# Cross-attention, ternary feed-forward and top-2 mixture-of-experts over 2048 tokens

A Trainium2 kernel in Tile, and a series of changes to it. Each change is traced through the code, then its result is given.

`load_prep` folds the attention weights into per-batch matrices in `W`, held as fp16 high and low parts that `PASSES` multiplies in three products. For each of four batches, `phase_a` does the attention, `phase_b` the quantized feed-forward, `phase_c` a linear layer, `phase_d` the normalization and top-2 routing, and `shared` the shared expert and the store of `X[b]` to `out`, while `expert` loads the routed weights into `W`. Routing builds a table that splits the 4096 token and expert pairs into at most `NBLK` = 39 blocks of 128 rows. Each block gathers rows of `xn_dram`, runs the gate, up and down matmuls with the block's expert `e`, and scatter-adds `y` into `out`, in a software pipeline of `gather`, `up` and `down`. Tiles come from tagged pools; a slot is released once every access to its tile has finished, and the scheduler places the semaphores.

## The inputs

The reference program's inputs, by name, type and shape:

~~~text
x: float32 [4, 512, 256]
ctx_1024: float32 [4, 64, 256]
L0_xattn_tab_g: float32 [256]
L0_xattn_tab_b: float32 [256]
L0_xattn_vid_g: float32 [256]
L0_xattn_vid_b: float32 [256]
L0_xattn_Wq: float32 [256, 768]
L0_xattn_Wk: float32 [256, 768]
L0_xattn_Wv: float32 [256, 768]
L0_xattn_q_g: float32 [768]
L0_xattn_q_b: float32 [768]
L0_xattn_k_g: float32 [768]
L0_xattn_k_b: float32 [768]
L0_xattn_Wo: float32 [768, 256]
L0_xattn_bo: float32 [256]
L0_ffn_w_gate: float32 [1024, 256]
L0_ffn_w_up: float32 [1024, 256]
L0_ffn_w_down: float32 [256, 1024]
L1_xattn_W: float32 [256, 512]
L1_xattn_b: float32 [256]
L1_ffn_Wr: float32 [256, 8]
L1_ffn_Wg: float32 [8, 256, 512]
L1_ffn_Wu: float32 [8, 256, 512]
L1_ffn_Wd: float32 [8, 512, 256]
L1_ffn_Sg: float32 [256, 512]
L1_ffn_Su: float32 [256, 512]
L1_ffn_Sd: float32 [512, 256]
~~~

## The kernel

This version passes the check below.

~~~python
from contextlib import ExitStack
import concourse.bass as bass
import concourse.tile as tile
from concourse import mybir
from concourse._compat import with_exitstack
from concourse.masks import make_identity
F16 = mybir.dt.float16
F32 = mybir.dt.float32
F8 = mybir.dt.float8e4
I32 = mybir.dt.int32
AF = mybir.ActivationFunctionType
ALU = mybir.AluOpType
AX = mybir.AxisListType
PSUM = bass.MemoryType.PSUM
DRAM = bass.MemoryType.DRAM
P = 128
NB = 4
NT = 4
D = 256
H = 12
J = 64
INNER = H * J
NE = 8
DFF = 512
NTOK = NB * NT * P
NBLK = NTOK * 2 // P + NE - 1
NCOL = 40
ROW = D + 2
EPS = 1e-5
MAGIC = 12582912.0
PASSES = ((0, 0), (0, 1), (1, 0))
ESZ = 6144
@with_exitstack
def body(ctx: ExitStack, tc: tile.TileContext, a, out, dbg=None):
    nc = tc.nc
    v, s, g, pe = nc.vector, nc.scalar, nc.gpsimd, nc.tensor
    dma = nc.sync.dma_start
    cp = ctx.enter_context(tc.tile_pool(name="cp", bufs=1))
    stg = ctx.enter_context(tc.tile_pool(name="stg", bufs=3))
    pA = ctx.enter_context(tc.tile_pool(name="pA", bufs=2, space=PSUM))
    pB = ctx.enter_context(tc.tile_pool(name="pB", bufs=4, space=PSUM))
    dr = ctx.enter_context(tc.tile_pool(name="dr", bufs=1, space=DRAM))
    cnt = [0]
    def psA(dt=F32, cols=1024):
        cnt[0] += 1
        return pA.tile([P, cols], dt, tag="A", name=f"psA{cnt[0]}")
    def psB(dt=F32, cols=512):
        cnt[0] += 1
        return pB.tile([P, cols], dt, tag="B", name=f"psB{cnt[0]}")
    def split(hi, lo, src, scale=1.0):
        s.activation(hi, src, AF.Copy, scale=scale)
        if scale == 1.0:
            v.tensor_tensor(lo, src, hi, ALU.subtract)
        else:
            v.scalar_tensor_tensor(lo, src, scale, hi, ALU.mult, ALU.subtract)
    W = cp.tile([P, NE, ESZ], F16, name="W")
    G = cp.tile([P, 2, 2, D], F16, name="G")
    ER = cp.tile([2, D], F16, name="ER")
    FGU = cp.tile([P, 2, 2, 1024], F8, name="FGU")
    FD = cp.tile([P, 8, D], F8, name="FD")
    SGU = cp.tile([P, 2, 2, 2, DFF], F16, name="SGU")
    SD = cp.tile([P, 4, 2, D], F16, name="SD")
    L1 = cp.tile([P, 2, 2, D], F16, name="L1")
    WR = cp.tile([P, 2, 2, NE], F16, name="WR")
    PR = cp.tile([36, D], F16, name="PR")
    idf = cp.tile([P, P], F32, name="idf")
    idh = cp.tile([P, P], F16, name="idh")
    onesf = cp.tile([P, P], F32, name="onesf")
    onesh = cp.tile([P, P], F16, name="onesh")
    tri = cp.tile([P, P], F16, name="tri")
    ind = cp.tile([36, NB], F16, name="ind")
    nh = cp.tile([P, 8], F32, name="nh")
    ph = cp.tile([P, 8], F32, name="ph")
    mcol = cp.tile([P, 1], F32, name="mcol")
    cc4 = cp.tile([P, 1], F32, name="cc4")
    mw = cp.tile([P, 3], F32, name="mw")
    RWd = dr.tile([NB, 5, INNER], F16, name="RWd")
    xn_dram = dr.tile([NTOK, ROW], F32, name="xn_dram")
    make_identity(nc, idf)
    v.tensor_copy(idh, idf)
    v.memset(onesf, 1.0)
    v.memset(onesh, 1.0)
    v.memset(nh, -0.5)
    v.memset(ph, 0.5)
    v.memset(mcol, MAGIC)
    g.affine_select(out=tri, in_=onesh, pattern=[[1, P]], compare_op=ALU.is_gt,
                    fill=0.0, base=0, channel_multiplier=-1)
    g.memset(ind, 0.0)
    for r0 in (0, 32):
        v.tensor_copy(ind[r0:r0 + 4], idh[0:4, 0:4])
    def pow_(o, i, e):
        g.tensor_tensor(o, i, e[:, :o.shape[1]], ALU.pow)
    def load_prep():
        with tc.tile_pool(name="pp", bufs=1) as pp:
            vec = pp.tile([32, P], F32, name="vec")
            r = 0
            for n, k in (("tab_g", 2), ("tab_b", 2), ("vid_g", 2), ("vid_b", 2),
                         ("q_g", 6), ("q_b", 6), ("k_g", 6), ("k_b", 6)):
                dma(out=vec[r:r + k, :], in_=a[f"L0_xattn_{n}"].rearrange("(k p) -> k p", p=P))
                r += k
            cx = pp.tile([P, 2, D], F32, name="cx")
            dma(out=cx, in_=a["ctx_1024"].rearrange("(t b) j d -> (b j) t d", t=2))
            raw = W[:, 0:2].rearrange("p e n -> p (e n)").bitcast(F32)
            wk, wq, wv = (raw[:, i * 1536:(i + 1) * 1536].rearrange("p (k n) -> p k n", k=2) for i in range(3))
            wo = raw[:, 4608:6144].rearrange("p (k n) -> p k n", k=6)
            wk2, wv2 = (W[:, 2, i * 3072:(i + 1) * 3072].rearrange("p (k l n) -> p k l n", k=2, l=2) for i in range(2))
            wo2 = W[:, 3, 0:3072].rearrange("p (k l n) -> p k l n", k=6, l=2)
            dma(out=wk, in_=a["L0_xattn_Wk"].rearrange("(k p) o -> p k o", p=P))
            dma(out=wq, in_=a["L0_xattn_Wq"].rearrange("(k p) o -> p k o", p=P))
            dma(out=wv, in_=a["L0_xattn_Wv"].rearrange("(k p) o -> p k o", p=P))
            dma(out=wo, in_=a["L0_xattn_Wo"].rearrange("(k p) o -> p k o", p=P))
            bo = pp.tile([64, D], F32, name="bo")
            dma(out=bo, in_=a["L0_xattn_bo"].partition_broadcast(64))
            pv = psB()
            pe.transpose(pv[:, :32], vec, idf[:32, :32])
            col = pp.tile([P, 32], F32, name="col")
            v.tensor_copy(col, pv[:, :32])
            tg, tb, vg, vb = (col[:, i:i + 2] for i in (0, 2, 4, 6))
            qg, qb, kg, kb = (col[:, i:i + 6] for i in (8, 14, 20, 26))
            st = pp.tile([P, 2, 6], F32, name="cst")
            mv = pp.tile([P, 2, 2], F32, name="cmv")
            for t in range(2):
                v.bn_stats(st[:, t], cx[:, t])
                v.bn_aggr(mv[:, t], st[:, t])
            cr = pp.tile([P, 2], F32, name="cr")
            v.tensor_scalar_add(cr, mv[:, :, 1], EPS)
            pow_(cr, cr, nh)
            kn = pp.tile([P, 2, D], F32, name="kn", tag="t2", bufs=2)
            for t in range(2):
                v.tensor_scalar(kn[:, t], cx[:, t], mv[:, t, 0:1], cr[:, t:t + 1], ALU.subtract, ALU.mult)
            pk = psB().rearrange("p (k n) -> p k n", k=2)
            for k in range(2):
                for t in range(2):
                    pe.transpose(pk[:, k, t * P:(t + 1) * P], kn[:, t, k * P:(k + 1) * P], idf)
            kvf = pp.tile([P, 2, D], F32, name="kvf", tag="t2", bufs=2)
            kvT = pp.tile([P, 2, 2, D], F16, name="kvT")
            for k in range(2):
                v.tensor_scalar(kvf[:, k], pk[:, k], tg[:, k:k + 1], tb[:, k:k + 1], ALU.mult, ALU.add)
                split(kvT[:, k, 0], kvT[:, k, 1], kvf[:, k])
            for k in range(2):
                split(wk2[:, k, 0], wk2[:, k, 1], wk[:, k], 16.0)
            kz = pp.tile([P, 2, INNER], F32, name="kz", tag="t6", bufs=2)
            for t in range(2):
                ps = psA()
                for o, n in ((0, 512), (512, 256)):
                    i = 0
                    for k in range(2):
                        for x_, w_ in PASSES:
                            pe.matmul(ps[:, o:o + n], lhsT=kvT[:, k, x_, t * P:(t + 1) * P],
                                      rhs=wk2[:, k, w_, o:o + n], start=i == 0, stop=i == 5)
                            i += 1
                kst = pp.tile([P, 2, 6], F32, name="kst", bufs=2)
                kmv = pp.tile([P, 2], F32, name="kmv", bufs=2)
                for c in range(2):
                    v.bn_stats(kst[:, c], ps[:, c * 384:(c + 1) * 384])
                v.bn_aggr(kmv, kst)
                kr = pp.tile([P, 2], F32, name="kr", bufs=2)
                v.tensor_scalar_add(kr[:, 0:1], kmv[:, 1:2], EPS * 256.0)
                pow_(kr[:, 0:1], kr[:, 0:1], nh)
                v.scalar_tensor_tensor(kr[:, 1:2], kmv[:, 0:1], -1.0, kr[:, 0:1], ALU.mult, ALU.mult)
                s.activation(kz[:, t], ps[:, :INNER], AF.Identity, scale=kr[:, 0:1], bias=kr[:, 1:2])
            kT = pp.tile([P, 6, D], F32, name="kT")
            kk = pp.tile([P, 6, 2, D], F16, name="kk")
            for c in range(6):
                ps = psB()
                for t in range(2):
                    pe.transpose(ps[:, t * P:(t + 1) * P], kz[:, t, c * P:(c + 1) * P], idf)
                v.tensor_scalar(kT[:, c], ps[:, :D], kg[:, c:c + 1], kb[:, c:c + 1], ALU.mult, ALU.add)
                s.activation(kk[:, c, 0], kT[:, c], AF.Copy, scale=qg[:, c:c + 1])
                v.scalar_tensor_tensor(kk[:, c, 1], kT[:, c], qg[:, c:c + 1], kk[:, c, 0], ALU.mult, ALU.subtract)
            nm = pp.tile([P, 2], F32, name="nm")
            v.tensor_reduce(nm, wq, AX.X, ALU.add)
            v.tensor_scalar_mul(nm, nm, -1.0 / INNER)
            wcg = pp.tile([P, 2, INNER], F32, name="wcg", tag="t6", bufs=2)
            for k in range(2):
                v.tensor_scalar_add(wq[:, k], wq[:, k], nm[:, k:k + 1])
                v.tensor_scalar_mul(wcg[:, k], wq[:, k], vg[:, k:k + 1])
            wcT = pp.tile([P, 6, 2, D], F16, name="wcT")
            for c in range(6):
                ps = psB()
                for k in range(2):
                    pe.transpose(ps[:, k * P:(k + 1) * P], wcg[:, k, c * P:(c + 1) * P], idf)
                split(wcT[:, c, 0], wcT[:, c, 1], ps[:, :D], 16.0)
            ps = psB()
            for c in range(6):
                for k in range(2):
                    pe.matmul(ps[:, c:c + 1], lhsT=wq[:, k, c * P:(c + 1) * P], rhs=vb[:, k:k + 1],
                              start=k == 0, stop=k == 1)
            cf = pp.tile([P, 6], F32, name="cf")
            v.tensor_copy(cf, ps[:, :6])
            c2 = pp.tile([P, 2, 6], F16, name="c2")
            split(c2[:, 0], c2[:, 1], cf)
            csq = pp.tile([P, 6], F32, name="csq")
            cs1 = pp.tile([P, 1], F32, name="cs1")
            v.tensor_tensor(csq, cf, cf, ALU.mult)
            v.tensor_reduce(cs1, csq, AX.X, ALU.add)
            ps = psB()
            pe.matmul(ps[:, 0:1], lhsT=onesf, rhs=cs1, start=True, stop=True)
            v.tensor_scalar_mul(cc4, ps[:, 0:1], 4.0)
            ps = psB()
            i = 0
            for c in range(6):
                for x_, w_ in PASSES:
                    pe.matmul(ps[0:1, :D], lhsT=c2[:, x_, c:c + 1], rhs=wcT[:, c, w_, :], start=i == 0, stop=i == 17)
                    i += 1
            elo = pp.tile([1, D], F16, name="elo")
            split(ER[0:1], elo, ps[0:1, :D], 0.5)
            dma(out=ER[1:2], in_=elo)
            for k in range(2):
                ps = psB()
                i = 0
                for c in range(6):
                    for x_, w_ in PASSES:
                        pe.matmul(ps[:, :D], lhsT=wcT[:, c, x_, k * P:(k + 1) * P], rhs=wcT[:, c, w_, :],
                                  start=i == 0, stop=i == 17)
                        i += 1
                split(G[:, k, 0], G[:, k, 1], ps[:, :D], 1.0 / 64)
            qc = pp.tile([P, 6, 2], F32, name="qc")
            v.tensor_scalar_mul(qc[:, :, 0], qb, 0.125)
            v.scalar_tensor_tensor(qc[:, :, 1], cf, 16.0, qg, ALU.mult, ALU.mult)
            rhi = pp.tile([2, NB, INNER], F16, name="rhi", tag="t6", bufs=2)
            rlo = pp.tile([2, NB, INNER], F16, name="rlo", tag="t6", bufs=2)
            for c, h in ((c, h) for c in range(0, 6, 2) for h in range(2)):
                ps = psB().rearrange("p (c n) -> p c n", c=2)
                hs = slice(h * 64, (h + 1) * 64)
                for c1 in range(2):
                    pe.matmul(ps[0:2, c1, :], lhsT=qc[hs, c + c1, :], rhs=kT[hs, c + c1, :], start=True, stop=True)
                for c1 in range(2):
                    src = ps[0:2, c1, :].rearrange("p (b j) -> p b j", b=NB)
                    hd = 2 * (c + c1) + h
                    split(rhi[:, :, hd * J:(hd + 1) * J], rlo[:, :, hd * J:(hd + 1) * J], src)
            rwv = RWd.rearrange("b r n -> r b n")
            dma(out=rwv[0:2], in_=rhi)
            dma(out=rwv[2:4], in_=rlo)
            dma(out=rwv[4:5], in_=rhi[0:1])
            mvw = W[:, 4:8, 0:3072].rearrange("p b (k l h j) -> p k l h b j", k=2, l=2, h=H)
            for c, h in ((c, h) for c in range(6) for h in range(2)):
                ps = psB().rearrange("p (k b j) -> p k b j", k=2, b=NB)
                hs = slice(h * 64, (h + 1) * 64)
                for k in range(2):
                    for i, (x_, w_) in enumerate(PASSES):
                        pe.matmul(ps[:, k], lhsT=wcT[hs, c, x_, k * P:(k + 1) * P], rhs=kk[hs, c, w_, :],
                                  start=i == 0, stop=i == 2)
                for k in range(2):
                    split(mvw[:, k, 0, 2 * c + h], mvw[:, k, 1, 2 * c + h], ps[:, k])
            for k in range(2):
                split(wv2[:, k, 0], wv2[:, k, 1], wv[:, k], 16.0)
            for c in range(0, 6, 2):
                split(wo2[:, c:c + 2, 0], wo2[:, c:c + 2, 1], wo[:, c:c + 2], 64.0)
            v.tensor_scalar_mul(bo, bo, 64.0)
            for c in range(6):
                vt = pp.tile([P, 2, NB, P], F16, name="vt", bufs=2)
                g.memset(vt, 0.0)
                ps = psB()
                i = 0
                for k in range(2):
                    for x_, w_ in PASSES:
                        pe.matmul(ps[:, :D], lhsT=wv2[:, k, x_, c * P:(c + 1) * P], rhs=kvT[:, k, w_, :],
                                  start=i == 0, stop=i == 5)
                        i += 1
                for h in range(2):
                    hs = slice(h * 64, (h + 1) * 64)
                    split(vt[hs, 0, :, hs], vt[hs, 1, :, hs],
                          ps[hs, :D].rearrange("p (b j) -> p b j", b=NB), 1.0 / 16)
                for b in range(NB):
                    ps = psB()
                    for i, (x_, w_) in enumerate(PASSES):
                        pe.matmul(ps[:, :D], lhsT=vt[:, x_, b, :], rhs=wo2[:, c, w_, :], start=i == 0, stop=i == 2)
                    dst = W[:, 4 + b, 3072:6144].rearrange("p (c l n) -> p c l n", c=6, l=2)
                    if c == 0:
                        v.tensor_tensor(ps[0:64, :D], ps[0:64, :D], bo, ALU.add)
                    split(dst[:, c, 0], dst[:, c, 1], ps[:, :D])
            lw = pp.tile([P, 2, 512], F32, name="lw", tag="t6", bufs=2)
            dma(out=lw, in_=a["L1_xattn_W"].rearrange("(e p) d -> p e d", p=P))
            lb = pp.tile([NB, D], F32, name="lb")
            dma(out=lb, in_=a["L1_xattn_b"].partition_broadcast(NB))
            w2T = pp.tile([P, 2, D], F32, name="w2T")
            for kc in range(4):
                ps = psB()
                for e in range(2):
                    pe.transpose(ps[:, e * P:(e + 1) * P], lw[:, e, kc * P:(kc + 1) * P], idf)
                if kc < 2:
                    split(L1[:, kc, 0], L1[:, kc, 1], ps[:, :D], 64.0)
                else:
                    v.tensor_copy(w2T[:, kc - 2], ps[:, :D])
            ib = pp.tile([P, 2], F32, name="ib")
            v.memset(ib, 0.0)
            v.memset(ib[0:64, 0:1], 1.0)
            v.memset(ib[64:128, 1:2], 1.0)
            ps = psB()
            for k in range(2):
                for t in range(2):
                    pe.matmul(ps[:, k * 4 + 2 * t:k * 4 + 2 * t + 2], lhsT=cx[:, t, k * P:(k + 1) * P], rhs=ib,
                              start=True, stop=True)
            csT = pp.tile([P, 2, NB], F32, name="csT")
            v.tensor_copy(csT.rearrange("p k b -> p (k b)"), ps[:, :8])
            ps = psB()
            for k in range(2):
                pe.matmul(ps[:NB, :D], lhsT=csT[:, k, :], rhs=w2T[:, k, :], start=k == 0, stop=k == 1)
            prf = pp.tile([NB, D], F32, name="prf")
            v.scalar_tensor_tensor(prf, lb, 64.0, ps[:NB, :D], ALU.mult, ALU.add)
            g.memset(PR, 0.0)
            s.copy(PR[0:4], prf)
            v.tensor_tensor(PR[32:36], prf, PR[0:4], ALU.subtract)
    load_prep()
    wk_ = ctx.enter_context(tc.tile_pool(name="wkp", bufs=2))
    def T(shape, dt, name, bufs=None):
        cnt[0] += 1
        name, bufs = {"qx": ("h2", 5), "qT": ("h2", 5), "hr": ("h2", 5), "hT": ("h2", 5), "ghT": ("h2", 5),
                      "hq": ("xn", 3), "xn": ("xn", 3), "xg": ("xT", 6), "jk": ("sg", 3), "y": ("X", 3),
                      "sg": ("sg", 3), "gxT": ("E", 2), "xT": ("xT", 6), "Pn": ("E", 2)}.get(name, (name, bufs))
        return wk_.tile(shape, dt, tag=name, name=f"{name}{cnt[0]}", bufs=bufs)
    X = {}
    xv = a["x"].rearrange("b (t p) d -> p b t d", p=P)
    def load_x(b):
        X[b] = T([P, NT, D], F32, "X", bufs=3)
        dma(out=X[b], in_=xv[:, b])
    for b in range(3):
        load_x(b)
    wrt = cp.tile([P, 2, NE], F32, name="wrt")
    dma(out=wrt, in_=a["L1_ffn_Wr"].rearrange("(k p) e -> p k e", p=P))
    split(WR[:, :, 0], WR[:, :, 1], wrt, 64.0)
    def stage(src, shape):
        for h in range(2):
            t = stg.tile([P, 512], F32, tag="stg", name=f"stg{cnt[0]}")
            cnt[0] += 1
            k = 512 // shape
            tv = t.rearrange("p (k n) -> p k n", n=shape)
            dma(out=tv, in_=src[h * k * P:(h + 1) * k * P].rearrange("(k p) n -> p k n", p=P))
            yield slice(h * k, (h + 1) * k), tv
    for gi, n in enumerate(("Sg", "Su")):
        for k, t in stage(a[f"L1_ffn_{n}"], DFF):
            split(SGU[:, k, 0, gi], SGU[:, k, 1, gi], t, 64.0)
    for k, t in stage(a["L1_ffn_Sd"], D):
        split(SD[:, k, 0], SD[:, k, 1], t, 64.0)
    def ffn_weights(wi, n):
        src = a[f"L0_ffn_{n}"]
        if wi < 2:
            src = src.rearrange("(h o p) k -> h p o k", h=4, p=P)
        else:
            src = src.rearrange("(o p) (q k) -> o q p k", p=P, q=2)
        def quarter(h):
            t = stg.tile([P, 512], F32, tag="stg", name=f"stg{cnt[0]}")
            cnt[0] += 1
            if wi < 2:
                dma(out=t.rearrange("p (o k) -> p o k", o=2), in_=src[h])
            else:
                dma(out=t, in_=src[h // 2, h % 2])
            return t
        am = T([P, 8], F32, "amw")
        for h in range(4):
            v.tensor_reduce(am[:, h:h + 1], quarter(h), AX.X, ALU.add, apply_absolute_value=True)
        ps = psB()
        for h in range(4):
            pe.matmul(ps[:, 0:1], lhsT=onesf, rhs=am[:, h:h + 1], start=h == 0, stop=h == 3)
        v.tensor_scalar(am[:, 4:5], ps[:, 0:1], 1.0 / (1024 * 256), 1e-5, ALU.mult, ALU.max)
        v.tensor_scalar_mul(mw[:, wi:wi + 1], am[:, 4:5], 1.0 / 127)
        v.reciprocal(am[:, 5:6], am[:, 4:5])
        for h in range(4):
            t = quarter(h)
            s.activation(t, t, AF.Identity, scale=am[:, 5:6], bias=mcol)
            q = T([P, 512], F16, "qw", bufs=1)
            v.tensor_scalar(q, t, -MAGIC, 1.0, ALU.add, ALU.min)
            pt = psB(F16, 512)
            if wi < 2:
                for k in range(2):
                    for o in range(2):
                        pe.transpose(pt[:, (k * 2 + o) * P:(k * 2 + o + 1) * P],
                                     q[:, o * D + k * P:o * D + (k + 1) * P], idh)
                v.tensor_scalar_max(FGU[:, :, wi, h * 256:(h + 1) * 256], pt.rearrange("p (k n) -> p k n", k=2), -1.0,
                                    saturate=False)
            else:
                o, kq = h // 2, h % 2
                for k in range(4):
                    pe.transpose(pt[:, k * P:(k + 1) * P], q[:, k * P:(k + 1) * P], idh)
                v.tensor_scalar_max(FD[:, kq * 4:kq * 4 + 4, o * P:(o + 1) * P],
                                    pt.rearrange("p (k n) -> p k n", k=4), -1.0, saturate=False)
    def expert(e):
        gu = W[:, e, 0:4096].rearrange("p (k l g n) -> p k l g n", k=2, l=2, g=2)
        for gi, n in enumerate(("Wg", "Wu")):
            for k, t in stage(a[f"L1_ffn_{n}"][e], DFF):
                split(gu[:, k, 0, gi], gu[:, k, 1, gi], t, 64.0)
        wd = W[:, e, 4096:6144].rearrange("p (k l n) -> p k l n", k=4, l=2)
        for k, t in stage(a["L1_ffn_Wd"][e], D):
            split(wd[:, k, 0], wd[:, k, 1], t, 64.0)
    def stats(b, tag):
        st = T([P, NT, 6], F32, "st")
        mv = T([P, NT, 2], F32, "mv")
        for t in range(NT):
            v.bn_stats(st[:, t], X[b][:, t])
            v.bn_aggr(mv[:, t], st[:, t])
        return mv
    def norm1(b):
        mv = stats(b, "n")
        r = T([P, NT], F32, "r1")
        v.tensor_scalar_add(r, mv[:, :, 1], EPS)
        pow_(r, r, nh)
        xn = T([P, NT, D], F32, "xn")
        for t in range(NT):
            v.tensor_scalar(xn[:, t], X[b][:, t], mv[:, t, 0:1], r[:, t:t + 1], ALU.subtract, ALU.mult)
        return xn
    def transposed(src):
        xT = []
        for t2 in range(0, NT, 2):
            ps = psB().rearrange("p (t k n) -> p t k n", t=2, k=2)
            for t in range(2):
                for k in range(2):
                    pe.transpose(ps[:, t, k], src[:, t2 + t, k * P:(k + 1) * P], idf)
            x = T([P, 2, 2, 2, P], F16, "xT")
            split(x[:, 0], x[:, 1], ps)
            xT.append(x)
        return xT
    def phase_a(b):
        mv = stats(b, "a")
        r = T([P, NT], F32, "r1")
        v.tensor_scalar(r, mv[:, :, 1], 1.0 + EPS, EPS * EPS, ALU.mult, ALU.add)
        pow_(r, r, nh)
        z = T([P, NT, D], F32, "xn")
        for t in range(NT):
            v.tensor_scalar(z[:, t], X[b][:, t], mv[:, t, 0:1], r[:, t:t + 1], ALU.subtract, ALU.mult)
        zT = transposed(z)
        acc = T([P, NT], F32, "acc")
        for t2 in range(0, NT, 2):
            ps = psB().rearrange("p (t n) -> p t n", t=2)
            for t in range(2):
                pe.matmul(ps[:, t], lhsT=onesh[0:2, :], rhs=ER, start=True, stop=False)
                i = 0
                for k in range(2):
                    for x_, w_ in PASSES:
                        pe.matmul(ps[:, t], lhsT=zT[t2 // 2][:, x_, t, k, :], rhs=G[:, k, w_, :], start=False, stop=i == 5)
                        i += 1
                jk = T([P, D], F32, "jk")
                v.tensor_tensor_reduce(jk, ps[:, t], z[:, t2 + t], 1.0, cc4[:, 0:1], ALU.mult, ALU.add,
                                       acc[:, t2 + t:t2 + t + 1])
        v.tensor_scalar(acc, acc, 16384.0 / (4 * INNER), EPS * 16384.0, ALU.mult, ALU.add)
        rq = T([P, NT], F32, "rq")
        pow_(rq, acc, nh)
        sd = T([P, NT], F32, "sd")
        pow_(sd, acc, ph)
        sh = T([P, NT], F16, "sh")
        v.tensor_copy(sh, sd)
        R = T([P, NT, 5], F32, "R")
        v.tensor_copy(R[:, :, 0], sh)
        v.tensor_copy(R[:, :, 2], sh)
        v.tensor_tensor(R[:, :, 4], sd, sh, ALU.subtract)
        v.memset(R[:, :, 1], 1.0)
        v.memset(R[:, :, 3], 1.0)
        ps = psB().rearrange("p (t n) -> p t n", t=NT)
        for t in range(NT):
            pe.transpose(ps[0:5, t], R[:, t, :], idf)
        RT = T([5, NT, P], F16, "RT", bufs=1)
        s.copy(RT, ps[0:5])
        M = W[:, 4 + b, 0:3072].rearrange("p (k l n) -> p k l n", k=2, l=2)
        VW = W[:, 4 + b, 3072:6144].rearrange("p (c l n) -> p c l n", c=6, l=2)
        RW = T([5, INNER], F16, "RW", bufs=1)
        dma(out=RW, in_=RWd[b])
        for t in range(NT):
            ps = psA()
            for o, n in ((0, 512), (512, 256)):
                pe.matmul(ps[:, o:o + n], lhsT=RT[:, t, :], rhs=RW[:, o:o + n], start=True, stop=False)
                i = 0
                for k in range(2):
                    for x_, w_ in PASSES:
                        pe.matmul(ps[:, o:o + n], lhsT=zT[t // 2][:, x_, t % 2, k, :], rhs=M[:, k, w_, o:o + n],
                                  start=False, stop=i == 5)
                        i += 1
            sv = ps[:, :INNER].rearrange("p (h j) -> p h j", h=H)
            mx = T([P, H], F32, "mx")
            v.tensor_reduce(mx, sv, AX.X, ALU.max)
            E = T([P, H, J], F32, "E")
            v.tensor_tensor(E, sv, mx.unsqueeze(2).to_broadcast([P, H, J]), ALU.subtract)
            s.activation(E, E, AF.Exp, scale=rq[:, t:t + 1])
            sm = T([P, H], F32, "sm")
            v.tensor_reduce(sm, E, AX.X, ALU.add)
            v.reciprocal(sm, sm)
            g.tensor_tensor(E, E, sm.unsqueeze(2).to_broadcast([P, H, J]), ALU.mult)
            Pn = E.rearrange("p h j -> p (h j)")
            ps = psA()
            for c in range(6):
                pe.transpose(ps[:, c * P:(c + 1) * P], Pn[:, c * P:(c + 1) * P], idf)
            PT = T([P, 2, INNER], F16, "PT")
            split(PT[:, 0], PT[:, 1], ps[:, :INNER], 1024.0)
            ps = psB()
            i = 0
            for c in range(6):
                for x_, w_ in PASSES:
                    pe.matmul(ps[:, :D], lhsT=PT[:, x_, c * P:(c + 1) * P], rhs=VW[:, c, w_, :], start=i == 0, stop=i == 17)
                    i += 1
            v.scalar_tensor_tensor(X[b][:, t], ps[:, :D], 1.0 / 65536, X[b][:, t], ALU.mult, ALU.add)
    def phase_b(b):
        xn = norm1(b)
        ab = T([P, NT], F32, "ab")
        v.tensor_reduce(ab, xn, AX.X, ALU.max, apply_absolute_value=True)
        v.tensor_scalar_max(ab, ab, 1e-5)
        sc = T([P, NT], F32, "sc")
        v.reciprocal(sc, ab)
        v.tensor_scalar_mul(sc, sc, 127.0)
        ag = T([P, NT], F32, "ag")
        au = T([P, NT], F32, "au")
        v.tensor_scalar_mul(ag, ab, mw[:, 0:1])
        v.tensor_scalar_mul(au, ab, mw[:, 1:2])
        au127 = T([P, NT], F32, "au127")
        v.tensor_scalar_mul(au127, au, 127.0)
        qx = T([P, NT, D], F16, "qx")
        for t in range(NT):
            s.activation(xn[:, t], xn[:, t], AF.Identity, scale=sc[:, t:t + 1], bias=mcol)
            g.tensor_scalar(qx[:, t], xn[:, t], 1.0, -MAGIC, ALU.mult, ALU.add)
        qT = T([P, NT, 2, P], F16, "qT")
        for t2 in range(0, NT, 2):
            ps = psB(F16, 512).rearrange("p (t k n) -> p t k n", t=2, k=2)
            for t in range(2):
                for k in range(2):
                    pe.transpose(ps[:, t, k], qx[:, t2 + t, k * P:(k + 1) * P], idh)
            v.tensor_copy(qT[:, t2:t2 + 2], ps)
        for t in range(NT):
            hq = T([P, 2, 512], F32, "hq")
            for hf in range(2):
                ps = psA().rearrange("p (g n) -> p g n", g=2)
                for gi in range(2):
                    for k in range(2):
                        pe.matmul(ps[:, gi], lhsT=qT[:, t, k], rhs=FGU[:, k, gi, hf * 512:(hf + 1) * 512],
                                  start=k == 0, stop=k == 1)
                sg = T([P, 512], F32, "sg")
                s.activation(sg, ps[:, 0], AF.Silu, scale=ag[:, t:t + 1])
                v.tensor_tensor(hq[:, hf], sg, ps[:, 1], ALU.mult)
            am = T([P, 4], F32, "am")
            v.tensor_reduce(am[:, 0:1], hq, AX.XY, ALU.max, apply_absolute_value=True)
            v.tensor_scalar(am[:, 1:2], am[:, 0:1], au[:, t:t + 1], 1e-5, ALU.mult, ALU.max)
            v.reciprocal(am[:, 2:3], am[:, 1:2])
            v.tensor_tensor(am[:, 2:3], am[:, 2:3], au127[:, t:t + 1], ALU.mult)
            v.tensor_tensor(am[:, 3:4], am[:, 1:2], mw[:, 2:3], ALU.mult)
            s.activation(hq, hq, AF.Identity, scale=am[:, 2:3], bias=mcol)
            hr = T([P, 1024], F16, "hr")
            g.tensor_scalar(hr, hq.rearrange("p a n -> p (a n)"), 1.0, -MAGIC, ALU.mult, ALU.add)
            ps = psB(F16, 1024)
            for c in range(8):
                pe.transpose(ps[:, c * P:(c + 1) * P], hr[:, c * P:(c + 1) * P], idh)
            hT = T([P, 8, P], F16, "hT")
            s.copy(hT.rearrange("p c n -> p (c n)"), ps)
            ps = psB()
            for c in range(8):
                pe.matmul(ps[:, :D], lhsT=hT[:, c], rhs=FD[:, c], start=c == 0, stop=c == 7)
            v.scalar_tensor_tensor(X[b][:, t], ps[:, :D], am[:, 3:4], X[b][:, t], ALU.mult, ALU.add)
    def phase_c(b):
        xn = norm1(b)
        xT = transposed(xn)
        for t2 in range(0, NT, 2):
            ps = psB().rearrange("p (t n) -> p t n", t=2)
            for t in range(2):
                pe.matmul(ps[:, t], lhsT=ind[:, b:b + 1].to_broadcast([36, P]), rhs=PR, start=True, stop=False)
                i = 0
                for k in range(2):
                    for x_, w_ in PASSES:
                        pe.matmul(ps[:, t], lhsT=xT[t2 // 2][:, x_, t, k, :], rhs=L1[:, k, w_, :], start=False, stop=i == 5)
                        i += 1
            v.scalar_tensor_tensor(X[b][:, t2:t2 + 2], ps, 1.0 / 64, X[b][:, t2:t2 + 2], ALU.mult, ALU.add)
    LT = [cp.tile([P, NT, 2], F32, name=f"wt{b}") for b in range(NB)]
    cm = cp.tile([P, NE], F16, name="cm")
    v.memset(cm, 0.0)
    invT = cp.tile([P, P], F32, name="invT")
    v.memset(invT, 0.0)
    em = cp.tile([P, NE], F32, name="em")
    g.iota(em, pattern=[[-1, NE]], base=NE, channel_multiplier=0, allow_small_or_imprecise_dtypes=True)
    e2k = cp.tile([P, NE], F32, name="e2k")
    g.iota(e2k, pattern=[[2048, NE]], base=0, channel_multiplier=0, allow_small_or_imprecise_dtypes=True)
    ior = cp.tile([P, P], F32, name="ior")
    g.iota(ior, pattern=[[1, P]], base=0, channel_multiplier=0, allow_small_or_imprecise_dtypes=True)
    tokp = cp.tile([P, NB * NT], F32, name="tokp")
    g.iota(tokp, pattern=[[P, NB * NT]], base=1, channel_multiplier=1, allow_small_or_imprecise_dtypes=True)
    tokn = cp.tile([P, NB * NT], F32, name="tokn")
    v.tensor_scalar_mul(tokn, tokp, -1.0)
    def bc8(x):
        return x.unsqueeze(2).to_broadcast([P, NT, NE])
    def route(b, xT):
        ps = psB()
        for t in range(NT):
            i = 0
            for k in range(2):
                for x_, w_ in PASSES:
                    pe.matmul(ps[:, t * NE:(t + 1) * NE], lhsT=xT[t // 2][:, x_, t % 2, k, :], rhs=WR[:, k, w_, :],
                              start=i == 0, stop=i == 5)
                    i += 1
        lg = ps[:, :NT * NE].rearrange("p (t e) -> p t e", t=NT)
        R8 = [P, NT, NE]
        p_ = T(R8, F32, "rp")
        m_ = T([P, NT], F32, "rm", bufs=8)
        v.tensor_reduce(m_, lg, AX.X, ALU.max)
        v.tensor_tensor(p_, lg, bc8(m_), ALU.subtract)
        s.activation(p_, p_, AF.Exp, scale=1.0 / 64)
        sm = T([P, NT], F32, "rm", bufs=8)
        v.tensor_reduce(sm, p_, AX.X, ALU.add)
        v.reciprocal(sm, sm)
        v.tensor_tensor(p_, p_, bc8(sm), ALU.mult)
        emb = em.unsqueeze(1).to_broadcast(R8)
        oh, mt = [], []
        for c in range(2):
            m1 = T([P, NT], F32, "rm", bufs=8)
            v.tensor_reduce(m1, p_, AX.X, ALU.max)
            eq = T(R8, F32, "req")
            v.tensor_tensor(eq, p_, bc8(m1), ALU.is_equal)
            v.tensor_tensor(eq, eq, emb, ALU.mult)
            mm = T([P, NT], F32, "rm", bufs=8)
            v.tensor_reduce(mm, eq, AX.X, ALU.max)
            o = T(R8, F32, "roh", bufs=4)
            v.tensor_tensor(o, eq, bc8(mm), ALU.is_equal)
            oh.append(o)
            mt.append(m1)
            if c == 0:
                v.scalar_tensor_tensor(p_, o, -2.0, p_, ALU.mult, ALU.add)
        dn = T([P, NT], F32, "rm", bufs=8)
        v.scalar_tensor_tensor(dn, mt[0], 1e-20, mt[1], ALU.add, ALU.add)
        v.reciprocal(dn, dn)
        for c in range(2):
            v.tensor_tensor(LT[b][:, :, c], mt[c], dn, ALU.mult)
        rows = xn_dram.rearrange("(b t p) d -> b p t d", b=NB, p=P)
        dma(out=rows[b, :, :, D:], in_=LT[b])
        mk = T(R8, F16, "rmk")
        v.tensor_tensor(mk, oh[0], oh[1], ALU.add)
        cu = T(R8, F16, "rcu")
        for t in range(NT):
            v.tensor_copy(cu[:, t], cm)
            v.tensor_tensor(cm, cm, mk[:, t], ALU.add)
        ps = psB()
        pe.matmul(ps[:, :32], lhsT=tri, rhs=mk.rearrange("p t e -> p (t e)"), start=True, stop=False)
        pe.matmul(ps[:, :32], lhsT=onesh, rhs=cu.rearrange("p t e -> p (t e)"), start=False, stop=True)
        rk = T(R8, F32, "rrk")
        v.tensor_tensor(rk, ps[:, :32].rearrange("p (t e) -> p t e", t=NT), e2k.unsqueeze(1).to_broadcast(R8), ALU.add)
        pi = psB()
        key = T([P, 2, NT], F32, "rkey")
        for c in range(2):
            tm = T(R8, F32, "req")
            v.tensor_tensor(tm, rk, oh[c], ALU.mult)
            v.tensor_reduce(key[:, c], tm, AX.X, ALU.add)
        cl = T([P, 2, NT], F32, "rcl")
        v.tensor_scalar(cl, key, -63.5, 1.0 / 128, ALU.add, ALU.mult)
        v.tensor_scalar(cl, cl, MAGIC, -MAGIC, ALU.add, ALU.add)
        v.scalar_tensor_tensor(key, cl, -128.0, key, ALU.mult, ALU.add)
        i = 0
        for c in range(2):
            tk = (tokp, tokn)[c]
            for t in range(NT):
                o1 = T([P, P], F16, "oh1", bufs=2)
                o2 = T([P, P], F16, "oh2", bufs=2)
                v.tensor_scalar(o1, ior, cl[:, c, t:t + 1], None, ALU.is_equal)
                bt = b * NT + t
                v.tensor_scalar(o2, ior, key[:, c, t:t + 1], tk[:, bt:bt + 1], ALU.is_equal, ALU.mult)
                pe.matmul(pi[:, :P], lhsT=o1, rhs=o2, start=i == 0, stop=i == 7)
                i += 1
        v.tensor_tensor(invT, invT, pi[:, :P], ALU.add)
    def phase_d(b):
        xn = norm1(b)
        rows = xn_dram.rearrange("(b t p) d -> b p t d", b=NB, p=P)
        dma(out=rows[b, :, :, 0:D], in_=xn)
        xT = transposed(xn)
        route(b, xT)
        return xT
    def shared(b, xT):
        for t2 in range(0, NT, 2):
            hT = T([P, 4, 2, 2 * P], F16, "shT", bufs=1)
            for m2 in range(0, 4, 2):
                ps = psA().rearrange("p (m g n) -> p m g n", m=2, g=2)
                for m in range(2):
                    for gi in range(2):
                        i = 0
                        for k in range(2):
                            for x_, w_ in PASSES:
                                pe.matmul(ps[:, m, gi].rearrange("p (t n) -> p t n", t=2),
                                          lhsT=SGU[:, k, w_, gi, (m2 + m) * P:(m2 + m + 1) * P],
                                          rhs=xT[t2 // 2][:, x_, :, k, :], start=i == 0, stop=i == 5)
                                i += 1
                sg = T([P, 512], F32, "sg").rearrange("p (m n) -> p m n", m=2)
                s.activation(sg, ps[:, :, 0], AF.Silu, scale=1.0 / 64)
                v.tensor_tensor(sg, sg, ps[:, :, 1], ALU.mult)
                split(hT[:, m2:m2 + 2, 0], hT[:, m2:m2 + 2, 1], sg)
            ps = psB().rearrange("p (t n) -> p t n", t=2)
            for t in range(2):
                i = 0
                for m in range(4):
                    for x_, w_ in PASSES:
                        pe.matmul(ps[:, t], lhsT=hT[:, m, x_, t * P:(t + 1) * P], rhs=SD[:, m, w_, :],
                                  start=i == 0, stop=i == 11)
                        i += 1
            v.scalar_tensor_tensor(X[b][:, t2:t2 + 2], ps, 1.0 / 4096, X[b][:, t2:t2 + 2], ALU.mult, ALU.add)
        dma(out=out[b * NT * P:(b + 1) * NT * P].rearrange("(t p) d -> p t d", p=P), in_=X[b])
    xTs = {}
    for b in range(NB):
        phase_a(b)
        if b == 0:
            for wi, n in enumerate(("w_gate", "w_up", "w_down")):
                ffn_weights(wi, n)
        expert(b)
        expert(4 + b)
        phase_b(b)
        phase_c(b)
        xT = phase_d(b)
        shared(b, xT)
        if b == 0:
            load_x(3)
    v.memset(stg_z := cp.tile([P, D], F32, name="zz"), 0.0)
    dma(out=out[NTOK:NTOK + P], in_=stg_z)
    ps = psB()
    pe.matmul(ps[:, :NE], lhsT=onesh, rhs=cm, start=True, stop=True)
    nb = cp.tile([P, NE], F32, name="nb")
    v.tensor_scalar(nb, ps[:, :NE], 1.0 / 128, 127.0 / 128 - 0.498, ALU.mult, ALU.add)
    v.tensor_scalar(nb, nb, MAGIC, -MAGIC, ALU.add, ALU.add)
    ce = cp.tile([P, NE], F32, name="ce")
    v.tensor_tensor_scan(ce, onesf[:, :NE], nb, 0.0, ALU.mult, ALU.add)
    e2p = cp.tile([P, NE], F32, name="e2p")
    g.memset(e2p, 1.0)
    g.affine_select(out=e2p, in_=e2p, pattern=[[-16, NE]], compare_op=ALU.is_ge, fill=0.0, base=0, channel_multiplier=1)
    g.affine_select(out=e2p, in_=e2p, pattern=[[16, NE]], compare_op=ALU.is_ge, fill=0.0, base=15, channel_multiplier=-1)
    eid16 = cp.tile([P, NE], F32, name="eid16")
    g.iota(eid16, pattern=[[-16, NE]], base=0, channel_multiplier=1, allow_small_or_imprecise_dtypes=True)
    cs = cp.tile([P, NE], F32, name="cs")
    v.tensor_tensor(cs, ce, nb, ALU.subtract)
    v.tensor_tensor(cs, cs, eid16, ALU.add)
    v.tensor_tensor(cs, cs, e2p, ALU.mult)
    tgt = cp.tile([P, 1], F32, name="tgt")
    v.tensor_reduce(tgt, cs, AX.X, ALU.add)
    sel = cp.tile([P, NCOL], F16, name="sel")
    v.tensor_scalar(sel, ior[:, :NCOL], tgt, None, ALU.is_equal)
    ivh = cp.tile([P, P], F16, name="ivh")
    v.tensor_copy(ivh, invT)
    ps = psB()
    pe.matmul(ps[:, :NCOL], lhsT=ivh, rhs=sel, start=True, stop=True)
    val = cp.tile([P, NCOL], F32, name="val")
    v.tensor_copy(val, ps[:, :NCOL])
    c1 = cp.tile([P, NCOL], F32, name="c1")
    c2_ = cp.tile([P, NCOL], F32, name="c2_")
    v.tensor_scalar(c1, val, 0.0, None, ALU.is_gt)
    v.tensor_scalar(c2_, val, 0.0, None, ALU.is_lt)
    tk = cp.tile([P, NCOL], F32, name="tk")
    v.scalar_tensor_tensor(tk, val, -1.0, val, ALU.mult, ALU.max)
    v.tensor_scalar_add(tk, tk, -1.0)
    gi_ = cp.tile([P, NCOL], I32, name="gi_")
    v.tensor_scalar_max(gi_, tk, 0.0)
    pad = cp.tile([P, 1], F32, name="pad")
    g.iota(pad, pattern=[[0, 1]], base=NTOK + 1, channel_multiplier=1, allow_small_or_imprecise_dtypes=True)
    z0 = cp.tile([P, NCOL], F32, name="z0")
    v.tensor_scalar(z0, val, 0.0, pad, ALU.is_equal, ALU.mult)
    si_ = cp.tile([P, NCOL], I32, name="si_")
    v.tensor_tensor(si_, z0, tk, ALU.add)
    cmp = T([P, NCOL, NE], F32, "E")
    v.tensor_tensor(cmp, ior[:, :NCOL].unsqueeze(2).to_broadcast([P, NCOL, NE]),
                    ce.unsqueeze(1).to_broadcast([P, NCOL, NE]), ALU.is_ge)
    ef = cp.tile([P, NCOL], F32, name="ef")
    v.tensor_reduce(ef, cmp, AX.X, ALU.add)
    ei = cp.tile([P, NCOL], I32, name="ei")
    v.tensor_scalar_min(ei, ef, float(NE - 1))
    WG = W[:, :, 0:4096].rearrange("p e (k l g n) -> p e k l g n", k=2, l=2, g=2)
    WD = W[:, :, 4096:6144].rearrange("p e (k l n) -> p e k l n", k=4, l=2)
    def gather(blk):
        xg = T([P, ROW], F32, "xg")
        g.indirect_dma_start(out=xg, out_offset=None, in_=xn_dram[:, :],
                             in_offset=bass.IndirectOffsetOnAxis(ap=gi_[:, blk:blk + 1], axis=0))
        wt = T([P, 2], F32, "wt", bufs=6)
        g.tensor_tensor(wt[:, 0:1], xg[:, D:D + 1], c1[:, blk:blk + 1], ALU.mult)
        g.tensor_tensor(wt[:, 1:2], xg[:, D + 1:D + 2], c2_[:, blk:blk + 1], ALU.mult)
        g.tensor_tensor(wt[:, 0:1], wt[:, 0:1], wt[:, 1:2], ALU.add)
        g.tensor_scalar_mul(wt[:, 0:1], wt[:, 0:1], 1.0 / 4096)
        return xg, wt
    def up(blk, xg):
        ps = psB().rearrange("p (k n) -> p k n", k=4)
        for k in range(2):
            pe.transpose(ps[:, k], xg[:, k * P:(k + 1) * P], idf)
        xT = T([P, 2, 2, P], F16, "gxT")
        split(xT[:, 0], xT[:, 1], ps[:, :2])
        e = nc.values_load(ei[0:1, blk:blk + 1], engines=[mybir.EngineType.PE], min_val=0, max_val=NE - 1,
                           skip_runtime_bounds_check_because="clamped")
        ps = psA().rearrange("p (g n) -> p g n", g=2)
        for gi in range(2):
            i = 0
            for k in range(2):
                for x_, w_ in PASSES:
                    pe.matmul(ps[:, gi], lhsT=xT[:, x_, k, :], rhs=WG[:, e, k, w_, gi, :], start=i == 0, stop=i == 5)
                    i += 1
        sg = T([P, 512], F32, "sg")
        s.activation(sg, ps[:, 0], AF.Silu, scale=1.0 / 64)
        v.tensor_tensor(sg, sg, ps[:, 1], ALU.mult)
        return e, sg
    def down(blk, e, sg, wt):
        ps = psB()
        for m in range(4):
            pe.transpose(ps[:, m * P:(m + 1) * P], sg[:, m * P:(m + 1) * P], idf)
        hT = T([P, 2, 4, P], F16, "ghT", bufs=2)
        pv = ps.rearrange("p (m n) -> p m n", m=4)
        split(hT[:, 0], hT[:, 1], pv)
        ps = psB()
        i = 0
        for m in range(4):
            for x_, w_ in PASSES:
                pe.matmul(ps[:, :D], lhsT=hT[:, x_, m, :], rhs=WD[:, e, m, w_, :], start=i == 0, stop=i == 11)
                i += 1
        y = T([P, D], F32, "y", bufs=3)
        s.activation(y, ps[:, :D], AF.Copy, scale=wt[:, 0:1])
        g.indirect_dma_start(out=out[:, :], out_offset=bass.IndirectOffsetOnAxis(ap=si_[:, blk:blk + 1], axis=0),
                             in_=y, in_offset=None, bounds_check=NTOK + P - 1, oob_is_err=True,
                             compute_op=ALU.add)
    xgs = {blk: gather(blk) for blk in range(3)}
    last = up(0, xgs[0][0])
    for blk in range(NBLK):
        if blk + 3 < NBLK:
            xgs[blk + 3] = gather(blk + 3)
        nxt = up(blk + 1, xgs[blk + 1][0]) if blk + 1 < NBLK else None
        down(blk, *last, xgs.pop(blk)[1])
        last = nxt
_INS = ["x", "ctx_1024", "L0_xattn_tab_g", "L0_xattn_tab_b", "L0_xattn_vid_g", "L0_xattn_vid_b", "L0_xattn_Wq",
        "L0_xattn_Wk", "L0_xattn_Wv", "L0_xattn_q_g", "L0_xattn_q_b", "L0_xattn_k_g", "L0_xattn_k_b", "L0_xattn_Wo",
        "L0_xattn_bo", "L0_ffn_w_gate", "L0_ffn_w_up", "L0_ffn_w_down", "L1_xattn_W", "L1_xattn_b", "L1_ffn_Wr",
        "L1_ffn_Wg", "L1_ffn_Wu", "L1_ffn_Wd", "L1_ffn_Sg", "L1_ffn_Su", "L1_ffn_Sd"]
def kernel(**inputs):
    import numpy as np
    import concourse.bacc as bacc
    from concourse.bass_utils import run_bass_kernel_spmd
    nc = bacc.Bacc("TRN2", target_bir_lowering=False, num_devices=1)
    arrays, aps = {}, {}
    for name in _INS:
        arr = np.ascontiguousarray(inputs[name])
        arrays[f"in_{name}_dram"] = arr
        aps[name] = nc.dram_tensor(f"in_{name}_dram", arr.shape, mybir.dt.from_np(arr.dtype), kind="ExternalInput").ap()
    out = nc.dram_tensor("out_0_dram", (NTOK + P, D), F32, kind="ExternalOutput").ap()
    with tile.TileContext(nc) as tc:
        body(tc, aps, out)
    r = run_bass_kernel_spmd(nc, [arrays], core_ids=[0])
    return r.results[0]["out_0_dram"][:NTOK].reshape(inputs["x"].shape)
~~~

## The check

Each version is built for the chip and then run in the instruction-level simulator with its race detector on. The run must end, and the outputs must be finite and agree with the reference within bounds. A version can fail by a data race (a PSUM bank conflict among them), a semaphore race, a deadlock, NaN or inf, wrong values, a read of memory that it has not written, or a refusal by the build. The simulator fills memory that was never written with NaN and refuses most reads of bytes that still belong to an earlier tile. Tile gives a tile its slot at its first write; tiles of one tag take their slots in the order in which the code first writes them, while other ready work may be reordered; a deadlock over slots is found when the kernel is built.

## Change 1, to the kernel above

~~~diff
--- before.py
+++ after.py
@@ -307,8 +307,8 @@
     def T(shape, dt, name, bufs=None):
         cnt[0] += 1
         name, bufs = {"qx": ("h2", 5), "qT": ("h2", 5), "hr": ("h2", 5), "hT": ("h2", 5), "ghT": ("h2", 5),
-                      "hq": ("xn", 3), "xn": ("xn", 3), "xg": ("xT", 6), "jk": ("sg", 3), "y": ("X", 3),
-                      "sg": ("sg", 3), "gxT": ("E", 2), "xT": ("xT", 6), "Pn": ("E", 2)}.get(name, (name, bufs))
+                      "hq": ("xn", 3), "xn": ("xn", 3), "xg": ("xn", 3), "jk": ("sg", 3), "y": ("sg", 3),
+                      "sg": ("sg", 3), "gxT": ("PT", 2), "xT": ("xT", 6), "Pn": ("E", 2)}.get(name, (name, bufs))
         return wk_.tile(shape, dt, tag=name, name=f"{name}{cnt[0]}", bufs=bufs)
     X = {}
     xv = a["x"].rearrange("b (t p) d -> p b t d", p=P)
@@ -749,17 +749,15 @@
     v.tensor_scalar_min(ei, ef, float(NE - 1))
     WG = W[:, :, 0:4096].rearrange("p e (k l g n) -> p e k l g n", k=2, l=2, g=2)
     WD = W[:, :, 4096:6144].rearrange("p e (k l n) -> p e k l n", k=4, l=2)
-    def gather(blk):
-        xg = T([P, ROW], F32, "xg")
+    for blk in range(NBLK):
+        xg = T([P, ROW], F32, "xg", bufs=3)
         g.indirect_dma_start(out=xg, out_offset=None, in_=xn_dram[:, :],
                              in_offset=bass.IndirectOffsetOnAxis(ap=gi_[:, blk:blk + 1], axis=0))
-        wt = T([P, 2], F32, "wt", bufs=6)
+        wt = T([P, 2], F32, "wt", bufs=3)
         g.tensor_tensor(wt[:, 0:1], xg[:, D:D + 1], c1[:, blk:blk + 1], ALU.mult)
         g.tensor_tensor(wt[:, 1:2], xg[:, D + 1:D + 2], c2_[:, blk:blk + 1], ALU.mult)
         g.tensor_tensor(wt[:, 0:1], wt[:, 0:1], wt[:, 1:2], ALU.add)
         g.tensor_scalar_mul(wt[:, 0:1], wt[:, 0:1], 1.0 / 4096)
-        return xg, wt
-    def up(blk, xg):
         ps = psB().rearrange("p (k n) -> p k n", k=4)
         for k in range(2):
             pe.transpose(ps[:, k], xg[:, k * P:(k + 1) * P], idf)
@@ -777,8 +775,6 @@
         sg = T([P, 512], F32, "sg")
         s.activation(sg, ps[:, 0], AF.Silu, scale=1.0 / 64)
         v.tensor_tensor(sg, sg, ps[:, 1], ALU.mult)
-        return e, sg
-    def down(blk, e, sg, wt):
         ps = psB()
         for m in range(4):
             pe.transpose(ps[:, m * P:(m + 1) * P], sg[:, m * P:(m + 1) * P], idf)
@@ -796,14 +792,6 @@
         g.indirect_dma_start(out=out[:, :], out_offset=bass.IndirectOffsetOnAxis(ap=si_[:, blk:blk + 1], axis=0),
                              in_=y, in_offset=None, bounds_check=NTOK + P - 1, oob_is_err=True,
                              compute_op=ALU.add)
-    xgs = {blk: gather(blk) for blk in range(3)}
-    last = up(0, xgs[0][0])
-    for blk in range(NBLK):
-        if blk + 3 < NBLK:
-            xgs[blk + 3] = gather(blk + 3)
-        nxt = up(blk + 1, xgs[blk + 1][0]) if blk + 1 < NBLK else None
-        down(blk, *last, xgs.pop(blk)[1])
-        last = nxt
 _INS = ["x", "ctx_1024", "L0_xattn_tab_g", "L0_xattn_tab_b", "L0_xattn_vid_g", "L0_xattn_vid_b", "L0_xattn_Wq",
         "L0_xattn_Wk", "L0_xattn_Wv", "L0_xattn_q_g", "L0_xattn_q_b", "L0_xattn_k_g", "L0_xattn_k_b", "L0_xattn_Wo",
         "L0_xattn_bo", "L0_ffn_w_gate", "L0_ffn_w_up", "L0_ffn_w_down", "L1_xattn_W", "L1_xattn_b", "L1_ffn_Wr",
~~~

The change merges `gather`, `up` and `down` into one straight loop over `blk`, cuts `wt` to three slots, and moves `xg`, `y` and `gxT` to the tags `xn`, `sg` and `PT`. Two things are to be checked: whether every `sg` and `y` tile in the shared `sg` tag gets a slot whose earlier readers can finish, and whether each block's scatter uses that block's own `e`, `sg` and `wt`.

The `sg` tag has three slots. Each block first writes `sg` in `s.activation(sg, ps[:, 0], AF.Silu, scale=1.0 / 64)` and `y` in `s.activation(y, ps[:, :D], AF.Copy, scale=wt[:, 0:1])`, so the order is sg0, y0, sg1, y1. The fourth, y1, takes sg0's slot, last read by block 0's four transposes. sg2 takes y0's slot, read only by block 0's scatter. In general y(n) displaces sg(n-1) and sg(n) displaces y(n-2); those readers need nothing from a later block, so each slot comes free. A `y` fills 1024 of 2048 bytes.

`e` is loaded from `ei[0:1, blk:blk + 1]`, and `wt` and `sg` are bound in the same iteration. Further down, `WD[:, e, m, w_, :]`, the transposes, `scale=wt[:, 0:1]` and `si_[:, blk:blk + 1]` read them before `blk` advances. `wt`, `xg` and `gxT` also have all readers inside their own block, so three, three and two slots turn over. An `xg` of 1032 bytes fits a 4096-byte slot, a `gxT` of 1024 one of 3072. All 39 blocks reach their scatter.

Verdict: it passes the check.

Result: the version passed the check.

## Change 2, on top of change 1

~~~diff
--- before.py
+++ after.py
@@ -307,8 +307,8 @@
     def T(shape, dt, name, bufs=None):
         cnt[0] += 1
         name, bufs = {"qx": ("h2", 5), "qT": ("h2", 5), "hr": ("h2", 5), "hT": ("h2", 5), "ghT": ("h2", 5),
-                      "hq": ("xn", 3), "xn": ("xn", 3), "xg": ("xn", 3), "jk": ("sg", 3), "y": ("sg", 3),
-                      "sg": ("sg", 3), "gxT": ("PT", 2), "xT": ("xT", 6), "Pn": ("E", 2)}.get(name, (name, bufs))
+                      "hq": ("xn", 3), "xn": ("xn", 3), "xg": ("xT", 6), "jk": ("sg", 3), "y": ("X", 3),
+                      "sg": ("sg", 3), "gxT": ("E", 2), "xT": ("xT", 6), "Pn": ("E", 2)}.get(name, (name, bufs))
         return wk_.tile(shape, dt, tag=name, name=f"{name}{cnt[0]}", bufs=bufs)
     X = {}
     xv = a["x"].rearrange("b (t p) d -> p b t d", p=P)
~~~

The change moves `xg`, `y` and `gxT` to the tags `xT`, `X` and `E`, while the expert blocks stay in one straight loop. Two things are to be checked: whether every `X` slot that a `y` tile takes has had its last `X[b]` read, including the store to `out`, and whether `gxT` can take an `E` slot once `cmp` and the earlier `gxT` tiles are read.

The `X` tag has three slots. Its first writes run X[0], X[1], X[2], X[3], then y0, y1 and on. X[3] takes X[0]'s slot, so y0, y1 and y2 take those of X[1], X[2] and X[3]. The last access of each is the store at the end of `shared(b)`, `dma(out=out[b * NT * P:(b + 1) * NT * P].rearrange("(t p) d -> p t d", p=P), in_=X[b])`, written before the block loop; nothing reads `X[b]` afterwards. The release waits for that store's completion. From y3 on, the displaced tile is y(n-3), whose only reader is its own scatter.

The `E` tag has two slots: sixteen `E` tiles, then `cmp`, then `gxT`. gxT0 displaces the last `E`, whose readers are in `phase_a(3)`. gxT1 displaces `cmp`, read only by `v.tensor_reduce(ef, cmp, AX.X, ALU.add)`. gxT(n) then displaces gxT(n-2), read by the 12 gate and up matmuls of block n-2. A `gxT` needs 1024 of 3072 bytes, a `y` 1024 of 4096, and an `xg` 1032 of 2048 in `xT`. No slot waits on a later block.

Verdict: it passes the check.

Result: the version passed the check.

## Change 3, on top of change 1

~~~diff
--- before.py
+++ after.py
@@ -359,7 +359,7 @@
         for h in range(4):
             t = quarter(h)
             s.activation(t, t, AF.Identity, scale=am[:, 5:6], bias=mcol)
-            q = T([P, 512], F16, "qw", bufs=1)
+            q = T([P, 512], F16, "qw")
             v.tensor_scalar(q, t, -MAGIC, 1.0, ALU.add, ALU.min)
             pt = psB(F16, 512)
             if wi < 2:
~~~

The change drops `bufs=1` from the `q` tile in `ffn_weights`, so the tag `qw` takes the default two slots of the `wkp` pool. Two things are to be checked: whether all pools still fit in SBUF with the second `qw` slot, and whether each `q` slot is rewritten only after the `pe.transpose` reads of its earlier tile have finished.

Every pool but `pp`, which closes inside `load_prep`, stays open to the end of `body`. With tiles padded to 32 bytes, `cp` takes 128384 bytes per partition, of which `W` is 98304, and `stg` takes three slots of 2048, or 6144. The Trainium skill's page "SBUF — State Buffer" gives 224 KiB per partition less 16 KiB of descriptor scratch, 208 KiB or 212992 bytes. That leaves at most 78464 for `wkp`.

In the version it starts from, the `wkp` tags sum to 77728 bytes: `X`, `xn` and `xT` 12288 each, `h2` 10240, `sg`, `E` and `PT` 6144 each, `shT` 4096, and the smaller ones 8096, with one `qw` slot of 1024 among them. `T` has no entry for `qw`, so without `bufs=1` the tag gets the two slots of `bufs=2`. The sum becomes 78752, which is at least 288 bytes more than remains.

For the second place, each `q` is read only by its quarter's `pe.transpose` calls, and a slot is released after all of them, so reuse is ordered. The pool itself, though, cannot be placed.

Verdict: the build refuses it.

Result: the version was refused by the build.

~~~text
ValueError: Not enough space for pool "wkp" with 76.90625 kb per partition, max_allocated=0 in MemoryType.SB. There was 76.46875 kb per partition left
  Pool allocated at kernel.py:306
  line 811, in kernel: body(tc, aps, out)
~~~

## Change 4, to the kernel above

~~~diff
--- before.py
+++ after.py
@@ -307,8 +307,8 @@
     def T(shape, dt, name, bufs=None):
         cnt[0] += 1
         name, bufs = {"qx": ("h2", 5), "qT": ("h2", 5), "hr": ("h2", 5), "hT": ("h2", 5), "ghT": ("h2", 5),
-                      "hq": ("xn", 3), "xn": ("xn", 3), "xg": ("xT", 6), "jk": ("sg", 3), "y": ("X", 3),
-                      "sg": ("sg", 3), "gxT": ("E", 2), "xT": ("xT", 6), "Pn": ("E", 2)}.get(name, (name, bufs))
+                      "hq": ("xn", 3), "xn": ("xn", 3), "xg": ("xn", 3), "jk": ("sg", 3), "y": ("sg", 3),
+                      "sg": ("sg", 3), "gxT": ("PT", 2), "xT": ("xT", 6), "Pn": ("E", 2)}.get(name, (name, bufs))
         return wk_.tile(shape, dt, tag=name, name=f"{name}{cnt[0]}", bufs=bufs)
     X = {}
     xv = a["x"].rearrange("b (t p) d -> p b t d", p=P)
~~~

The change moves `xg`, `y` and `gxT` to the tags `xn`, `sg` and `PT`, and keeps the pipelined `gather`, `up` and `down` loop. Two things are to be checked: whether three `sg` slots suffice when `up(blk + 1)` writes its `sg` before `down(blk)` writes `y`, and whether `gather(blk + 3)` finds an `xn` slot whose earlier `xg` has all its readers emitted before it.

`up(0)` writes sg0; then each iteration writes sg(blk+1) in `up(blk + 1, ...)` and y(blk) in `down`. The order in the tag is sg0, sg1, y0, sg2, y1, sg3, y2. With three slots, sg2 displaces sg0, whose transposes are in `down(0)`, already emitted. y1 displaces sg1, whose transposes head `down(1)` and feed y1 through `hT`. sg3 displaces y0, read by the scatter of block 0. So from y1 and sg3 on, y(n) waits on sg(n), sg(n) on y(n-3), and the closing y38 on y36; every such reader stands earlier in the code, and three slots suffice.

`gather(blk + 3)` needs the slot of xg(blk) among three. That tile is read by two multiplies in `gather(blk)` and two transposes in `up(blk)`, which ran before the loop for block 0 and otherwise in the preceding iteration. `down(blk)` takes `e`, `sg` and `wt`, and no `xg`. Four `wt` tiles are then live, of six slots. gxT(n) displaces gxT(n-2) in `PT`, read by the matmuls of `up(n-2)`. Every slot is freed by earlier work.

Verdict: it passes the check.

Result: the version passed the check.
